# A change to a kernel

A Trainium2 kernel in raw Bass. Each change is traced through the code before it is run; then its result is given, and at the end why.

## The inputs

From the reference program:

~~~python
kernel_name = 'mk_recurrent_d2_jaxref_r8_53f242'
~~~

The reference program's inputs, by name, type and shape:

~~~text
L0_attn_x: float32 [8, 512, 128]
L0_attn_Wq: float32 [2, 128, 128]
L0_attn_Wk: float32 [128, 128]
L0_attn_Wv: float32 [128, 128]
L0_attn_Wo: float32 [128, 256]
L0_ffn_router_w: float32 [8, 128]
L0_ffn_w1_w: float32 [8, 512, 128]
L0_ffn_w1_b: float32 [8, 512]
L0_ffn_w2_w: float32 [8, 128, 512]
L0_ffn_w2_b: float32 [8, 128]
L0_ffn_wg_w: float32 [8, 512, 128]
L0_ffn_wg_b: float32 [8, 512]
L1_attn_conv_w: float32 [128, 7]
L1_attn_norm1_w: float32 [128]
L1_attn_norm2_w: float32 [128]
L1_attn_Wdecay: float32 [128, 128]
L1_attn_bdecay: float32 [128]
L1_attn_Wgate: float32 [128, 128]
L1_attn_bgate: float32 [128]
L1_attn_state_scale: float32 []
L1_attn_Wk: float32 [128, 32]
L1_attn_M: float32 [32, 32]
L1_attn_Wmem: float32 [32, 128]
L1_attn_mem_scale: float32 []
L1_attn_Wc: float32 [384, 128]
L1_attn_bc: float32 [128]
L1_attn_Wup: float32 [128, 512]
L1_attn_Wg: float32 [128, 512]
L1_attn_Wdown: float32 [512, 128]
L1_ffn_weight: float32 [128, 128]
L1_ffn_aux_weight1: float32 [128, 128]
L1_ffn_aux_weight2: float32 [128, 128]
L1_ffn_bias: float32 [128]
~~~

## The kernel

This version passes the check below. Parts that the changes do not touch are left out, as marked.

~~~python
from contextlib import ExitStack
import numpy as np
import concourse.bass as bass
from concourse import mybir
F32 = mybir.dt.float32
BF16 = mybir.dt.bfloat16
U32 = mybir.dt.uint32
I32 = mybir.dt.int32
ALU = mybir.AluOpType
ACT = mybir.ActivationFunctionType
AX = mybir.AxisListType
P = 128
NSEQ, SEQ = 8, 512
TPS = SEQ // P
NT = NSEQ * TPS
E, F = 8, 512
FC = F // P
TAPS = 7
PAD = TAPS - 1
SLOT_TILES = 2 * NT + E - 1
SLOTS = SLOT_TILES * P
ROW = P + 2
# ... lines 23 to 33 left out
SCAT_BURST = 4
# ... lines 35 to 40 left out
KEPT = 4
# ... lines 42 to 52 left out
def build(nc, t, out):
    ctx = ExitStack()
    with ctx:
        def sb(name, shape, dt=F32):
            return ctx.enter_context(nc.sbuf_tensor(name, shape, dt))
        def sem(name):
            return ctx.enter_context(nc.semaphore(name))
        X = sb("X", [P, NT, P])
        XR = sb("XR", [P, NT, ROW])
        XN = XR[:, :, 0:P]
# ... lines 63 to 88 left out
        TAPW = sb("TAPW", [P, TAPS - KEPT, P])
# ... lines 90 to 93 left out
        CHN = sb("CHN", [P, 3, P])
# ... lines 95 to 193 left out
        TAPX = free[-1].rearrange("p (j d) -> p j d", j=KEPT)
# ... lines 195 to 211 left out
        HP1 = W2E[:].rearrange("p e c d -> p (e c d)")[:, 0:PAD + SEQ]
        CUM = W2E[:].rearrange("p e c d -> p (e c d)")[:, 2 * SEQ:3 * SEQ + 1]
        MIXL = W2E[:].rearrange("p e c d -> p (e c d)")[:, 4 * SEQ:5 * SEQ]
        Y0 = XR[:].rearrange("p n d -> p (n d)")[:, 0:NT * P].rearrange("p (n d) -> p n d", d=P)
        Y1 = XNT[:].rearrange("p (n d) -> p n d", d=P)
        B = [ctx.enter_context(nc.psum_tensor(f"bank{i}", [P, 512], F32)) for i in range(8)]
        slots_x = nc.dram_tensor("slots_x", [SLOTS, ROW], F32, kind="Internal").ap()
        rows_y = nc.dram_tensor("rows_y", [2 * TOKENS + FILL * P, P], F32, kind="Internal").ap()
        ident = CST[:, C_ID:C_ID + P]
        identb = BFC[:, 0, :]
        maskb = BFC[:, 1, :]
        lowb = BFC[:, 2, :]
        rows_in = [sem(f"rows_in{b}") for b in range(NSEQ)]
        ld_first = sem("ld_first")
        ld_const = sem("ld_const")
        ld_attn = sem("ld_attn")
        ld_moe = sem("ld_moe")
        ld_l1 = sem("ld_l1")
        dve_own = sem("dve_own")
        pool_own = sem("pool_own")
        prep = sem("prep")
        one_set = sem("one_set")
        a_st = sem("a_st")
        a_mv = sem("a_mv")
        a_rstd = sem("a_rstd")
        a_nmr = sem("a_nmr")
        a_ve = sem("a_ve")
        a_xn = sem("a_xn")
        a_tr = sem("a_tr")
        a_xnt = sem("a_xnt")
        a_lg = sem("a_lg")
        lg_out = sem("lg_out")
        r_own = sem("r_own")
        r_scan = sem("r_scan")
        r_top = sem("r_top")
        r_mask = sem("r_mask")
        vo_done = sem("vo_done")
        cvo_done = sem("cvo_done")
        r_sh = sem("r_sh")
        r_exp = sem("r_exp")
        r_m = sem("r_m")
        r_cnt = sem("r_cnt")
        r_cnt_out = sem("r_cnt_out")
        r_gate0 = sem("r_gate0")
        r_gate1 = sem("r_gate1")
        a_xn2 = sem("a_xn2")
        ld_up = sem("ld_up")
        r_slot = sem("r_slot")
# ... lines 260 to 266 stand in the diff
        qk_done = sem("qk_done")
        s_full = sem("s_full")
        max_done = sem("max_done")
        exp_done = sem("exp_done")
        rd_done = sem("rd_done")
        t_done = sem("t_done")
        pt_done = sem("pt_done")
        pv_done = sem("pv_done")
        o0_done = sem("o0_done")
        o_done = sem("o_done")
        c_ld = [sem(f"c_ld{u}") for u in range(2)]
        dst_set = sem("dst_set")
        c_sum = sem("c_sum")
        w_ld = [sem(f"w_ld{q}") for q in range(WBUFS)]
        c_wu = sem("c_wu")
        tags_ld = sem("tags_ld")
        c_xt = sem("c_xt")
        c_g = sem("c_g")
        c_h = sem("c_h")
        c_gelu = sem("c_gelu")
        c_ht = sem("c_ht")
        c_y = sem("c_y")
        c_yo = sem("c_yo")
# ... lines 290 to 295 stand in the diff
        d_mo, d_g0, d_sg, d_x1, d_mv, d_xn, d_tr, d_xnt, d_ht = (
            sem(n) for n in ("d_mo", "d_g0", "d_sg", "d_x1", "d_mv", "d_xn", "d_tr", "d_xnt", "d_ht"))
        d_dg, d_td, d_tg, d_cum, d_w, d_v, d_sta, d_comb, d_taps, d_mix, d_sq, d_ss, d_sse, d_rs, d_bc, d_h2 = (
            sem(n) for n in ("d_dg", "d_td", "d_tg", "d_cum", "d_w", "d_v", "d_sta", "d_comb", "d_taps", "d_mix",
                             "d_sq", "d_ss", "d_sse", "d_rs", "d_bc", "d_h2"))
        d_f1, d_fg, d_g, d_u, d_sil, d_uu, d_dn, d_s, d_of, d_ot, d_out, d_st = (
            sem(n) for n in ("d_f1", "d_fg", "d_g", "d_u", "d_sil", "d_uu", "d_dn", "d_s", "d_of", "d_ot", "d_out",
                             "d_st"))
        d_own = sem("d_own")
        d_xp, d_ve, d_vv, d_r1, d_hs, d_trh, d_da, d_gp, d_u1 = (
            sem(n) for n in ("d_xp", "d_ve", "d_vv", "d_r1", "d_hs", "d_trh", "d_da", "d_gp", "d_u1"))
        d_th = sem("d_th")
        d_loc0 = sem("d_loc0")
        d_loc = sem("d_loc")
        d_rr, d_dg0 = sem("d_rr"), sem("d_dg0")
        d_dec = sem("d_dec")
        d_zero = sem("d_zero")
        d_act = sem("d_act")
        d_mg = sem("d_mg")
        d_mt = sem("d_mt")
        d_xm = sem("d_xm")
        d_nmr = sem("d_nmr")
        block = ctx.enter_context(nc.Block())
        def locals_done(b):
            return (LOCAL - 1) * b
        def half_tiles(half):
            return slice(NT - TPS + half * TPS // 2, NT - TPS + (half + 1) * TPS // 2)
        WIDE = [P, NT, E]
        def by_expert(v):
            return v.rearrange("p (n e) -> p n e", e=E)
        numbers = CST[:, None, C_EXN:C_EXN + E].broadcast_to(WIDE)
        def on_vector(b):
            return 2 if b in (2, 5, 7) else 1
        LAST_DOWN, LAST_BACK = (7, 4), (5, 6)
        def mixed(b):
            return MIXL if b == NSEQ - 1 else MIX
        def roots_bank(b):
            return 0 if b == NSEQ - 1 else 7
        def back_bank(b):
            return 1 if b == NSEQ - 2 else 5
        def half_cols(half):
            return slice(half * SEQ // 2, (half + 1) * SEQ // 2)
        N_CONST, N_ATTN, N_MOE, N_L1, N_UP = 1, 4, 3 + 2 * E, 6, 3
        x_in = t["x"].rearrange("(b i p) d -> b p i d", b=NSEQ, p=P)
        out_r = out.rearrange("(n p) d -> p n d", p=P)
        slots_x_t = slots_x.rearrange("(j p) d -> p j d", p=P)
        slots_x_b = slots_x.rearrange("(n r) d -> r n d", r=BLK)
        rows_y_t = rows_y[0:2 * TOKENS, :].rearrange("(k n p) d -> p k n d", k=2, p=P)
        @block.sync
        def _(sp):
# ... lines 346 to 349 left out
                    sp.dma_start(ROUT[:], t["router"]).then_inc(ld_first, 16)
                if b == 3:
                    sp.dma_start(CST[:, P:], t["consts"][:, P:]).then_inc(ld_const, 16)
            for name, dst, count in (("wqk", WQK, ld_attn), ("wqs", WQS, ld_attn), ("rope", ROPE, ld_attn),
                                     ("vo", VO, ld_attn), ("vec", VEC, ld_l1), ("w3", W3, ld_l1), ("wmt", WMT, ld_l1)):
                sp.dma_start(dst[:], t[name]).then_inc(count, 16)
            sp.dma_start(MWK[:, 0:32], t["m"]).then_inc(ld_l1, 16)
            sp.dma_start(MWK[:, 32:], t["wkt"]).then_inc(ld_l1, 16)
            sp.dma_start(SCL[:], t["scl"].partition_broadcast(P)).then_inc(ld_l1, 16)
            sp.wait_ge(zero_set, 2)
            for n in range(8):
                first, end = FILL * n, min(FILL * (n + 1), SLOT_TILES)
                sp.dma_start(slots_x[first * P:end * P, :].rearrange("(p j) d -> p j d", p=P),
                             ZERO[:, 0:end - first, :]).then_inc(zero_out, 16)
            sp.dma_start(BGT[:], t["bg"]).then_inc(ld_moe, 16)
            sp.dma_start(B1T[:], t["b1"]).then_inc(ld_moe, 16)
            expert = sp.alloc_register("sp_expert")
            def load_expert(j, q):
                sp.reg_load(expert, TEXP[0:1, bass.ds(j, 1)])
                e = sp.snap(expert, min_val=0, max_val=E - 1)
                sp.dma_start(WB[:, q:q + 1, :], t["wgu"][:, bass.ds(e, 1), 0:F]).then_inc(w_ld[q], 16)
            sp.wait_ge(r_texp, 1)
            sp.wait_ge(r_gate1, 1)
            sp.wait_ge(zero_out, 16 * 8)
            for n in range(PACE, PACE + WBUFS):
                sp.wait_ge(proj_full, n)
                load_expert(n - PACE, n - PACE)
            for e in range(E):
                sp.wait_ge(proj_full, PACE + WBUFS + e)
                sp.dma_start(SPARE[:, e, :], t["wgu"][:, e, F:2 * F]).then_inc(ld_moe, 16)
            sp.wait_ge(r_slot, 2)
            for e in range(E):
                sp.wait_ge(proj_full, PACE + WBUFS + E + e // 2)
                sp.dma_start(W2E[:, e, :, :], t["w2"][:, e, :, :]).then_inc(ld_moe, 16)
            sp.wait_ge(proj_full, 4 * NB)
            sp.dma_start(B2E[:], t["b2"].partition_broadcast(P)).then_inc(ld_moe, 16)
            sp.dma_start(WUP[:], t["wup"]).then_inc(ld_up, 16)
            sp.dma_start(WGT[:], t["wgt"]).then_inc(ld_up, 16)
            sp.dma_start(WDN[:], t["wdn"]).then_inc(ld_up, 16)
            def load_tiles(j, u, n):
                for k in range(P // BLK):
                    sp.dma_start(XG[u][k * BLK:(k + 1) * BLK, 0:n * P].rearrange("r (i c) -> r i c", c=BLK),
                                 slots_x_b[:, bass.ds(j * (P // BLK), n * (P // BLK)), k * BLK:(k + 1) * BLK]
                                 ).then_inc(c_ld[u], 16)
            def c_step(j, q, tiles=2, load=True):
                if q % 2 and tiles:
                    sp.wait_ge(c_xt, j + 1)
                    load_tiles(j + 3, q // 2, tiles)
# ... lines 398 to 404 stand in the diff
            sp.wait_ge(tags_ld, 16)
            sp.dma_start(TAGS[:, TAGS_FIRST:, :], slots_x_t[:, TAGS_FIRST:, P:ROW]).then_inc(tags_ld, 16)
            for j in range(WBUFS):
                c_step(j, j)
            with sp.Fori(1, C_ROUNDS) as i:
                for q in range(WBUFS):
                    c_step(i * WBUFS + q, q)
            for j in range(C_ROUNDS * WBUFS, SLOT_TILES - 3):
                c_step(j, j % WBUFS, min(2, SLOT_TILES - 3 - j), load=j + WBUFS < SLOT_TILES)
            for u in range(2):
                sp.wait_ge(c_st[u], 16 * stores(u))
            for b in range(NSEQ):
                for k, y in ((0, Y0), (1, Y1)):
                    sp.dma_start(y[:, b * TPS:(b + 1) * TPS, :], rows_y_t[:, k, b * TPS:(b + 1) * TPS, :]
                                 ).then_inc(rows_in[b], 16)
            with sp.Fori(0, NSEQ - 1) as b:
                sp.wait_ge(d_out, b + 1)
                sp.dma_start(out_r[:, bass.ds(b * TPS, TPS), :], X[:, bass.ds(b * TPS, TPS), :]).then_inc(d_st, 16)
            for half in range(2):
                sp.wait_ge(d_out, NSEQ + half)
                sp.dma_start(out_r[:, half_tiles(half), :], X[:, half_tiles(half), :]).then_inc(d_st, 16)
            sp.wait_ge(d_st, 16 * (NSEQ + 1))
        @block.gpsimd
        def _(pool):
            pool.memset(ONB[:], 1.0).then_inc(one_set, 1)
            pool.memset(HALF[:], -0.5).then_inc(pool_own, 1)
            pool.memset(ONES[:], 1.0).then_inc(prep, 1)
            pool.memset(ZERO, 0.0).then_inc(zero_set, 1)
            def roots(b):
                tiles = slice(b * TPS, (b + 1) * TPS)
                pool.wait_ge(a_ve, b + 1)
                pool.wait_ge(pool_own, 1)
                pool.tensor_tensor(RSTD[:, tiles], VE[:, tiles], HALF[:, tiles], ALU.pow).then_inc(a_rstd, 1)
            routed = [0]
            def link(ins):
                routed[0] += 1
                ins.then_inc(r_own, 1)
                pool.wait_ge(r_own, routed[0])
            def turned_half(part):
                pool.wait_ge(proj_free, part + 1)
                pool.tensor_tensor(QT[0][part], RT[part % 2][0], RT[part % 2][1], ALU.subtract).then_inc(qk_done, 1)
            def slots(k):
                picked = PIC[:, k, :]
                link(pool.tensor_tensor(picked, POS.rearrange("p n e -> p (n e)"), OH[:, k, :], ALU.mult))
                four = PIC4.rearrange("p (n e) -> p n e", e=E // 2)
                two = PIC2.rearrange("p (n e) -> p n e", e=E // 4)
                each = by_expert(picked)
                link(pool.tensor_tensor(four, each[:, :, 0:4], each[:, :, 4:8], ALU.add))
                link(pool.tensor_tensor(two, four[:, :, 0:2], four[:, :, 2:4], ALU.add))
                link(pool.tensor_tensor(SLF[:, k, :, None], two[:, :, 0:1], two[:, :, 1:2], ALU.add))
                pool.tensor_copy(SLOT[:, k, :], SLF[:, k, :]).then_inc(r_slot, 1)
            for b in range(NSEQ):
                roots(b)
                if b == 4:
                    pool.wait_ge(ld_const, 16 * N_CONST)
                    pool.wait_ge(zero_set, 1)
                    pool.tensor_copy(ZERO[:, :, P:P + 1], CST[:, C_PAD:C_PAD + FILL, None]).then_inc(zero_set, 1)
            pool.tensor_copy(BFC[:].rearrange("p a b -> p (a b)"), CST[:, 0:3 * P]).then_inc(prep, 1)
            for part in range(3):
                turned_half(part)
            pool.wait_ge(lg_out, 1)
            pool.wait_ge(r_top, 2)
            pool.tensor_tensor(DIF, TOP[:, 1, :], TOP[:, 0, :], ALU.subtract).then_inc(r_sh, 1)
            pool.tensor_tensor(SH, LGS, TOP[:, 0, :, None].broadcast_to(WIDE), ALU.subtract).then_inc(r_sh, 1)
            pool.wait_ge(ld_l1, 16 * N_L1)
            pool.tensor_scalar(WST[:], W3[:, 3, :], SCL[:, 0:1], 0.5, ALU.mult, ALU.mult).then_inc(w_ready, 1)
            pool.tensor_scalar(HB[:], VEC[:, V_BDEC:V_BGATE + 1], 0.5, None, ALU.mult).then_inc(w_ready, 1)
            pool.wait_ge(r_cnt_out, 1)
            pool.wait_ge(r_scan, 1)
            link(pool.tensor_tensor(POS, LOWER, EXB[:, :, 0:NT].rearrange("p e n -> p n e"), ALU.add))
            slots(0)
            pool.wait_ge(a_xn, NSEQ)
            pool.wait_ge(a_xn2, NSEQ)
            pool.wait_ge(a_tr, NSEQ)
            pool.wait_ge(r_exp, 1)
            pool.wait_ge(r_gate0, 1)
            pool.tensor_tensor(GATE[1], DIF, GATE[0], ALU.mult).then_inc(r_gate1, 1)
            pool.tensor_copy(XR[:, :, P:], TAG[:, 0, :, :]).then_inc(tagged, 1)
# ... lines 483 to 522 stand in the diff
            def c_send(j, q):
                pool.wait_ge(c_yo, j + 1)
                pool.indirect_dma_start(
                    out=rows_y, out_offset=bass.IndirectOffsetOnAxis(ap=DST[:, j:j + 1], axis=0),
                    in_=YO[q % 2][:], in_offset=None).then_inc(c_st[q % 2], 16)
            rows_of(0, TAGS_FIRST, 1)
            rows_of(TAGS_FIRST, SLOT_TILES, 2)
            pool.wait_ge(dst_set, 2)
            for j in range(SLOT_TILES):
                c_send(j, j % WBUFS)
            pool.wait_ge(c_y, SLOT_TILES)
            def front(b):
                tiles = slice(b * TPS, (b + 1) * TPS)
                pool.wait_ge(d_g0, b + 1)
                pool.tensor_tensor(Y0[:, tiles, :], Y0[:, tiles, :], SA[:, tiles, :], ALU.mult).then_inc(d_sg, 1)
            def add_x(b):
                tiles = slice(b * TPS, (b + 1) * TPS)
                pool.wait_ge(d_sg, b + 1)
                pool.tensor_tensor(X[:, tiles, :], X[:, tiles, :], Y0[:, tiles, :], ALU.add).then_inc(d_xp, 1)
            def scales(b):
                pool.wait_ge(d_vv, b + 1)
                if b >= 2:
                    pool.wait_ge(d_xn, b)
                    pool.wait_ge(d_hs, b)
                if b == 0:
                    pool.tensor_tensor(RV0[:, TPS:], VV0[:, TPS:], HALF[:, 0:TPS], ALU.pow).then_inc(d_rr, 1)
                    pool.tensor_tensor(RV0[:, 0:TPS], VV0[:, 0:TPS], HALF[:, 0:TPS], ALU.pow).then_inc(d_r1, 1)
                    return
                pool.tensor_tensor(RV1, VV1, HALF[:, 0:2 * TPS], ALU.pow).then_inc(d_r1, 1)
            def update_gated(b):
                pool.wait_ge(d_gp, b + 1)
                pool.wait_ge(d_ht, b + 1)
                pool.tensor_tensor(GTE, GTE, HP1[:, PAD:], ALU.mult).then_inc(d_u1, 1)
            def update(b):
                pool.wait_ge(d_w, b + 1)
                pool.wait_ge(d_u1, b + 1)
                pool.tensor_tensor(GTE, GTE, CLP, ALU.mult).then_inc(d_v, 1)
            def gate_out(b):
                pool.wait_ge(d_s, b + 1)
                pool.wait_ge(d_fg, b + 1)
                pool.tensor_tensor(OF, OF, G1, ALU.mult).then_inc(d_of, 1)
            def rms(b):
                pool.wait_ge(d_sse, b + 1)
                pool.tensor_tensor(RS, SSE, HALF[:, 0:TPS], ALU.pow).then_inc(d_rs, 1)
            def both(b):
                tiles = slice(b * TPS, (b + 1) * TPS)
                pool.wait_ge(rows_in[b], 16 * 3)
                pool.tensor_tensor(Y0[:, tiles, :], Y0[:, tiles, :], Y1[:, tiles, :], ALU.add).then_inc(d_mo, 1)
            pool.memset(CUM[:, 0:1], 1.0).then_inc(d_zero, 1)
            pool.memset(HP1[:, 0:PAD], 0.0).then_inc(d_zero, 1)
# ... lines 573 to 605 left out
        def _(pe):
# ... lines 607 to 730 left out
            def composite(step):
# ... lines 732 to 736 left out
                if step == 1:
                    pe.wait_ge(w_c1, 1)
                    pe.wait_ge(w_d1, 1)
                    pe.matmul(B[7][0:32, P:2 * P], MWK[:, 0:32], CHN[0:32, 0, :], start=True, stop=True
                              ).then_inc(w_t2, 1)
                    pe.matmul(B[7][:, 0:P], W3[:, 7, :], CHN[:, 2, :], start=True, stop=True).then_inc(w_f2, 1)
                if step == 2:
                    pe.wait_ge(w_c2, 1)
                    pe.wait_ge(w_gf, 1)
                    pe.matmul(B[7][:, 2 * P:3 * P], MWK[:, 32:], CHN[0:32, 1, :], start=True, stop=True
# ... lines 747 to 833 left out
            def d_gates(b):
# ... lines 835 to 842 left out
                def gate():
                    pe.matmul(B[3][:], W3[:, 1, :], HP1[:, PAD:], start=True, stop=True).then_inc(d_dg, 1)
                def decay():
                    pe.matmul(B[2][:], W3[:, 0, :], HP1[:, PAD:], start=True, stop=True).then_inc(d_dg0, 1)
# ... lines 847 to 852 left out
            def d_first_conv():
                pe.wait_ge(w_am, TAPS)
                for j in range(TAPS):
                    if j == KEPT:
                        d_turn(0)
                    tap = TAPX[:, j, :] if j < KEPT else TAPW[:, j - KEPT, :]
                    mm = pe.matmul(B[4][:], tap, HP1[:, j:j + SEQ], start=(j == 0), stop=False)
                mm.then_inc(d_taps, 1)
            def d_conv(b):
                pe.wait_ge(d_mix, b)
                for j in range(LOCAL, TAPS):
                    pe.matmul(B[4][:], TAPW[:, j - KEPT, :], HP1[:, j:j + SEQ], start=(j == LOCAL), stop=False)
# ... lines 865 to 924 left out
            def d_down(b, c):
                pe.wait_ge(d_uu, FC * b + (c + 1))
                mm = pe.matmul(B[7][:], WDN[:, c, :], UU[:, c, :], start=(c == 0), stop=(c == FC - 1))
                if c == FC - 1:
                    mm.then_inc(d_dn, 1)
            def d_back(b):
                pe.wait_ge(d_of, b + 1)
                pe.wait_ge(d_sil, FC * b + FC)
                for i in range(TPS):
                    mm = pe.transpose(B[back_bank(b)][:, i * P:(i + 1) * P], OF[:, i * P:(i + 1) * P], ident)
                mm.then_inc(d_ot, 1)
            def d_step(b, first=False, last=False):
                if not first and not last:
                    d_conv_end(b)
                if not last:
                    d_state(b)
                    d_turn_scaled(b + 1)
                    d_ffn1(b)
                    if not first:
                        d_back(b - 1)
                    d_squares(b)
                    d_gates(b + 1)
                    d_roots(b)
                    d_turn(b + 1)
                    d_conv(b + 1)
                else:
                    d_squares(b)
                    d_ffn1(b)
                    keep_warm(3, 2)
                    d_back(b - 1)
                    d_roots(b)
                    keep_warm(3, 4)
                d_up(b, 0)
                d_up(b, 1, last)
                d_up(b, 2)
                down = d_last_down if last else (lambda c: d_down(b, c))
                down(0)
                d_up(b, 3)
                down(1)
                if last:
                    d_mixed_back()
                if b == NSEQ - 2:
                    d_conv_end(b + 1)
                    d_state(b + 1)
                down(2)
                down(3)
            pe.wait_ge(c_ht, SLOT_TILES)
# ... lines 972 to 978 stand in the diff
            pe.wait_ge(pt_done, NS * NSEQ)
            pe.wait_ge(o_done, TPS * NSEQ)
            d_turn_scaled(0)
            keep_warm(5, 3)
            d_gates(0)
            d_first_conv()
            d_step(0, first=True)
            for b in range(1, NSEQ - 1):
                d_step(b)
            d_step(NSEQ - 1, last=True)
            d_last_back(0)
            d_last_back(1)
        @block.vector
        def _(dve):
            own = [0]
            def link(ins):
                own[0] += 1
                ins.then_inc(dve_own, 1)
                dve.wait_ge(dve_own, own[0])
            def stats(b):
                dve.wait_ge(rows_in[b], 16)
                for n in range(b * TPS, (b + 1) * TPS):
                    s = dve.bn_stats(ST[:, n, :], X[:, n, :])
                s.then_inc(a_st, 1)
            def moments(b):
                dve.wait_ge(a_st, b + 1)
                for n in range(b * TPS, (b + 1) * TPS):
                    s = dve.bn_aggr(MV[:, n, :], ST[:, n, :])
                s.then_inc(a_mv, 1)
            def radicand(b):
                tiles = slice(b * TPS, (b + 1) * TPS)
                dve.wait_ge(a_mv, b + 1)
                dve.tensor_scalar(VE[:, tiles], MV[:, tiles, 1], LN_EPS, None, ALU.add).then_inc(a_ve, 1)
            def spread(b):
                tiles = slice(b * TPS, (b + 1) * TPS)
                dve.wait_ge(a_rstd, b + 1)
                dve.scalar_tensor_tensor(out=NMR[:, tiles], in0=MV[:, tiles, 0], scalar=-1.0, in1=RSTD[:, tiles],
                                         op0=ALU.mult, op1=ALU.mult).then_inc(a_nmr, 1)
            def normalise(b):
                dve.wait_ge(a_rstd, b + 1)
                for n in range(b * TPS, b * TPS + on_vector(b)):
                    s = dve.tensor_scalar(XN[:, n, :], X[:, n, :], MV[:, n, 0:1], RSTD[:, n:n + 1], ALU.subtract,
                                          ALU.mult)
                s.then_inc(a_xn, 1)
            stats(0)
            moments(0)
            radicand(0)
# ... lines 1026 to 1044 left out
            def mark(k):
                link(dve.tensor_tensor(by_expert(OH[:, k, :]), numbers, IXF[:, k, :, None].broadcast_to(WIDE),
                                       ALU.is_equal))
                if k == 0:
                    dve.scalar_tensor_tensor(out=LG2, in0=by_expert(OH[:, 0, :]), scalar=BELOW,
                                             in1=LGS, op0=ALU.mult, op1=ALU.add
                                             ).then_inc(r_mask, 1)
                    dve.wait_ge(r_mask, 1)
                else:
                    dve.tensor_tensor(MB, OH[:, 0, :], OH[:, 1, :], ALU.add).then_inc(r_m, 1)
            def offsets():
                dve.wait_ge(r_cnt_out, 1)
                link(dve.tensor_reduce(SUMT, TOTS[:, :, 1:], AX.X, ALU.add))
                link(dve.tensor_scalar(REM, SUMT, (P - 1) / 2, ULP_IS_P, ALU.add, ALU.add))
                link(dve.tensor_scalar(TCN, REM, ULP_IS_P, None, ALU.subtract))
                dve.wait_ge(prep, 3)
                link(dve.tensor_tensor_scan(CTL, ONES, TCN, 0.0, ALU.mult, ALU.add))
                link(dve.tensor_tensor(TOTS[:, :, 0], CTL, TCN, ALU.subtract))
                dve.tensor_tensor_scan(EXB.rearrange("p e n -> p (e n)"),
                                       CST[:, C_RESET:C_RESET + E * (NT + 1)],
                                       TOTS.rearrange("p e n -> p (e n)"), 0.0, ALU.mult, ALU.add).then_inc(r_scan, 1)
            def gates():
                dve.wait_ge(r_exp, 1)
                link(dve.tensor_reduce(SUME, SH, AX.X, ALU.add))
                dve.reciprocal(GATE[0], SUME).then_inc(r_gate0, 1)
            def experts(part):
# ... lines 1071 to 1074 left out
                if part == 1:
                    link(dve.tensor_reduce(TEF, CM2, AX.X, ALU.add))
# ... lines 1077 to 1096 left out
            def rope_end(b, u, part):
# ... lines 1098 to 1104 left out
                dve.tensor_tensor(QT[u][part], first, second, ALU.add).then_inc(qk_done, 1)
            def combine(b, c):
# ... lines 1107 to 1112 left out
                dve.scalar_tensor_tensor(out=SA[:, bass.ds(b * TPS + i, 1), :].rearrange("p a d -> p (a d)"), in0=reg,
                                         scalar=RD[:, k:k + 1], in1=O0[c], op0=ALU.mult, op1=ALU.add
# ... lines 1115 to 1170 left out
            def c_out(j, q, e):
                u = q % 2
                dve.wait_ge(c_y, j + 1)
                dve.tensor_tensor(YB[u][:, None, :], B[5 + u][:, None, 0:P], B2E[:, bass.ds(e, 1), :], ALU.add
# ... lines 1175 to 1189 left out
            def c_step(j, q, last=False):
# ... lines 1191 to 1199 left out
                for c in range(FC):
                    dve.wait_ge(c_gelu, FC * j + (c + 1))
                    s = dve.scalar_tensor_tensor(out=HT[u][:, c, :], in0=B[3 + u][:, c * P:(c + 1) * P],
                                                 scalar=B1T[:, bass.ds(e, 1), c], in1=ZB[u][:, c, :], op0=ALU.add,
# ... lines 1204 to 1228 left out
            def d_early_gate(b):
                dve.wait_ge(d_th, b + 1)
                y = Y0[:, tiles(b), :]
                dve.scalar_tensor_tensor(out=y, in0=SIL[:, b, :].rearrange("p (i d) -> p i d", d=P), scalar=1.0, in1=y,
                                         op0=ALU.add, op1=ALU.mult).then_inc(d_g0, 1)
            def d_first_both():
                dve.wait_ge(rows_in[0], 16 * 3)
                dve.tensor_tensor(Y0[:, 0:TPS, :], Y0[:, 0:TPS, :], Y1[:, 0:TPS, :], ALU.add).then_inc(d_mo, 1)
# ... lines 1237 to 1239 left out
            def d_first_gate():
                dve.wait_ge(d_th, 1)
                dve.wait_ge(d_sg, 1)
                dve.scalar_tensor_tensor(out=Y0[:, 0:TPS, :], in0=SIL[:, 0, :].rearrange("p (i d) -> p i d", d=P),
                                         scalar=1.0, in1=SA[:, 0:TPS, :], op0=ALU.add, op1=ALU.mult).then_inc(d_g0, 1)
# ... lines 1245 to 1257 left out
            def d_first_gated():
                dve.wait_ge(d_gp, 1)
                dve.wait_ge(d_ht, 1)
                dve.tensor_tensor(GTE, GTE, HP1[:, PAD:], ALU.mult).then_inc(d_u1, 1)
# ... lines 1262 to 1265 left out
            def d_add_x(b):
                dve.wait_ge(d_sg, b + 1)
                dve.scalar_tensor_tensor(out=X[:, tiles(b), :], in0=Y0[:, tiles(b), :], scalar=0.5,
                                         in1=X[:, tiles(b), :], op0=ALU.mult, op1=ALU.add).then_inc(d_x1, 1)
# ... lines 1270 to 1279 left out
            def d_radicands(b, mv=MV1, vv=VV1):
                var = mv[:, :, 1]
                dve.wait_ge(d_mv, b + 1)
                dve.scalar_tensor_tensor(out=vv[:, 0:TPS], in0=var, scalar=LN_EPS, in1=var, op0=ALU.add, op1=ALU.max
                                         ).then_inc(d_ve, 1)
                dve.wait_ge(d_ve, b + 1)
                dve.scalar_tensor_tensor(out=vv[:, TPS:], in0=vv[:, 0:TPS], scalar=RMS_EPS, in1=var, op0=ALU.mult,
                                         op1=ALU.add).then_inc(d_vv, 1)
# ... lines 1288 to 1306 left out
            def d_cumulate(b):
                dve.wait_ge(d_dec, b + 1)
                dve.tensor_tensor_scan(CUM[:, 1:], DEC, ZERO1, 1.0, ALU.mult, ALU.add).then_inc(d_cum, 1)
# ... lines 1310 to 1314 left out
            def d_scan(b):
# ... lines 1316 to 1318 left out
                dve.tensor_tensor_scan(STA, GTE, DEC, 0.0, ALU.add, ALU.mult).then_inc(d_sta, 1)
            def d_mixed(b):
# ... lines 1321 to 1324 left out
                dve.scalar_tensor_tensor(out=mixed(b), in0=B[4][:], scalar=VEC[:, V_BC:V_BC + 1], in1=XNT1, op0=ALU.add,
                                         op1=ALU.add).then_inc(d_mix, 1)
            def d_meansq(b):
# ... lines 1328 to 1330 left out
                dve.tensor_scalar(SSE, B[roots_bank(b)][:, 0:TPS], RMS_EPS, None, ALU.add).then_inc(d_sse, 1)
            def d_local(b, j):
# ... lines 1333 to 1335 left out
                dve.scalar_tensor_tensor(out=LOC, in0=HP1[:, j:j + SEQ], scalar=VEC[:, V_CONV + j:V_CONV + j + 1],
                                         in1=LOC, op0=ALU.mult, op1=ALU.add).then_inc(d_loc, 1)
# ... lines 1338 to 1352 left out
            def d_mixed_add():
                last = slice(NT - TPS, NT)
                dve.wait_ge(d_mt, 1)
                dve.tensor_tensor(X[:, last, :], X[:, last, :], B[1][:].rearrange("p (i d) -> p i d", d=P), ALU.add
# ... lines 1357 to 1362 left out
            def d_last_add(half):
# ... lines 1364 to 1366 left out
                dve.tensor_tensor(x, x, B[LAST_BACK[half]][:, half_cols(half)].rearrange("p (i d) -> p i d", d=P), ALU.add
                                  ).then_inc(d_out, 1)
            def d_sum(b):
# ... lines 1370 to 1372 left out
                dve.tensor_tensor(OF, B[7][:], MIX, ALU.add).then_inc(d_s, 1)
            def d_add(b):
                dve.wait_ge(d_ot, b + 1)
                dve.tensor_tensor(X[:, tiles(b), :], X[:, tiles(b), :], B[back_bank(b)][:].rearrange("p (i d) -> p i d", d=P),
                                  ALU.add).then_inc(d_out, 1)
# ... lines 1378 to 1458 left out
        def _(act):
# ... lines 1460 to 1474 left out
            def composite(step):
                if step == 0:
# ... lines 1477 to 1479 left out
                    act.activation(CHN[0:32, 0, :], B[7][0:32, 0:P], ACT.Copy).then_inc(w_c1, 1)
                    act.activation(CHN[:, 2, :], B[7][:, 3 * P:4 * P], ACT.Copy).then_inc(w_d1, 1)
                if step == 1:
                    act.wait_ge(w_t2, 1)
                    act.wait_ge(w_f2, 1)
                    act.activation(CHN[0:32, 1, :], B[7][0:32, P:2 * P], ACT.Copy).then_inc(w_c2, 1)
                    act.activation(GF[:], B[7][:, 0:P], ACT.Copy).then_inc(w_gf, 1)
                if step == 2:
                    act.wait_ge(w_t3, 1)
                    act.activation(CHN[:, 0, :], B[7][:, 2 * P:3 * P], ACT.Copy, scale=SCL[:, 1:2]).then_inc(w_c3, 1)
# ... lines 1490 to 1527 left out
                               ).then_inc(pt_done, 1)
            def head0(b, c):
                k = {0: 0, 1: 1, 2: 4, 3: 5}[c]
                n = NS * b + k
                act.wait_ge(pv_done, n + 1)
                act.wait_ge(rd_done, n + 1)
                reg = B[6 + k % 2][:, 0:P]
                act.activation(O0[c], reg, ACT.Copy, scale=RD[:, k:k + 1]).then_inc(o0_done, 1)
            def attend(b, u, first=False, last=False):
                for k in range(NS):
                    if k in (3, 4):
                        head0(b, k - 3)
                    if k == 7:
                        head0(b, 2)
                    if k == 0 and not first:
                        head0(b - 1, 3)
                    exponent(b, k)
                    if not (first and k == 0):
                        turned(b if k else b - 1, (k - 1) % NS)
                    if isinstance(b, int) and b == 0:
                        if k == 2:
                            counted()
                        if k == 3:
                            exponents()
                        if k >= 4 and k - 4 + KEPT < TAPS:
                            j = k - 4 + KEPT
                            act.activation(TAPW[:, k - 4, :], W3[:, 2, :], ACT.Copy,
                                           scale=VEC[:, V_CONV + j:V_CONV + j + 1]).then_inc(w_am, 1)
                    if last:
                        if k == 4:
                            d_tanh(0)
                        if k == 6:
                            d_tanh(1)
                if not last:
                    values(b + 1, 1 - u)
            def finish(b):
                turned(b, NS - 1)
                head0(b, 3)
                bring_table(ACT.Gelu if b < NSEQ - 1 else ACT.Silu)
            def counted():
                act.wait_ge(r_cnt, 1)
                act.activation(TOTS[:, :, 1:], B[1][:, NT * E:2 * NT * E].rearrange("p (n e) -> p e n", e=E), ACT.Copy)
                act.activation(LOWER.rearrange("p n e -> p (n e)"), B[1][:, 0:NT * E], ACT.Copy).then_inc(r_cnt_out, 1)
            def exponents():
                act.wait_ge(r_sh, 2)
                act.activation(SH, SH, ACT.Exp)
                act.activation(DIF, DIF, ACT.Exp).then_inc(r_exp, 1)
            attend(0, 0, first=True)
# ... lines 1576 to 1582 stand in the diff
                    act.wait_ge(c_h, j - 1)
                act.activation(WU[:, u:u + 1, :], SPARE[:, bass.ds(e, 1), :], ACT.Copy).then_inc(c_wu, 1)
            def c_gelu_of(j, u, e):
                act.wait_ge(c_g, j + 1)
                if not (isinstance(j, int) and j < 2):
                    act.wait_ge(c_ht, j - 1)
                for c in range(FC):
                    act.activation(ZB[u][:, c, :], B[1 + u][:, c * P:(c + 1) * P], ACT.Gelu,
                                   bias=BGT[:, bass.ds(e, 1), c]).then_inc(c_gelu, 1)
            e_next, e_this = (act.alloc_register(f"act_expert_{n}") for n in ("next", "this"))
            def c_step(j, q, last=False):
                e = act.snap(e_this, min_val=0, max_val=E - 1)
                if not last:
                    act.reg_load(e_next, TEXP[0:1, bass.ds(j + 1, 1)])
                    c_up_weights(j + 1, 1 - q % 2, act.snap(e_next, min_val=0, max_val=E - 1))
                c_gelu_of(j, q % 2, e)
                if not last:
                    act.reg_mov(e_this, e_next)
            act.wait_ge(ld_moe, 16 * N_MOE)
            act.wait_ge(pv_done, NS * NB)
            act.wait_ge(o_done, TPS * NB)
            act.wait_ge(r_texp, 1)
            act.reg_load(e_this, TEXP[0:1, 0:1])
            c_up_weights(0, 0, act.snap(e_this, min_val=0, max_val=E - 1))
            for j in range(WBUFS):
                c_step(j, j)
            with act.Fori(1, C_ROUNDS) as i:
                for q in range(WBUFS):
                    c_step(i * WBUFS + q, q)
            for j in range(C_ROUNDS * WBUFS, SLOT_TILES):
                c_step(j, j % WBUFS, last=j == SLOT_TILES - 1)
            bring_table(ACT.Exp)
            act.wait_ge(c_wu, SLOT_TILES)
            for j in range(KEPT):
                act.activation(TAPX[:, j, :], W3[:, 2, :], ACT.Copy, scale=VEC[:, V_CONV + j:V_CONV + j + 1]
                               ).then_inc(w_am, 1)
            def d_front2(b):
                if isinstance(b, int) and b == 2:
                    act.wait_ge(d_g0, 2)
                act.wait_ge(d_mo, b + 1)
                y = Y0[:, bass.ds(b * TPS, TPS), :]
                act.activation(y, y, ACT.Silu).then_inc(d_g0, 1)
            def d_tanh(b):
                act.wait_ge(d_mo, b + 1)
                act.activation(SIL[:, b, :], Y0[:, b * TPS:(b + 1) * TPS, :].rearrange("p i d -> p (i d)"), ACT.Tanh,
                               scale=0.5).then_inc(d_th, 1)
            def d_turned(b):
                act.wait_ge(d_trh, b + 1)
# ... lines 1631 to 1634 left out
                act.activation(HP1[:, PAD:], B[1][:], ACT.Copy, scale=VEC[:, V_N1:V_N1 + 1]).then_inc(d_ht, 1)
# ... lines 1636 to 1682 left out
                    act.wait_ge(d_tr, b)
                act.wait_ge(d_trh, b)
                act.wait_ge(d_nmr, b + 1)
                for i in range(TPS):
                    x = X[:, bass.ds(b * TPS + i, 1), :].rearrange("p a d -> p (a d)")
                    s = act.activation(HS1[:, i, :], x, ACT.Identity, bias=NMRS[:, i:i + 1], scale=RRMS[:, i:i + 1])
                s.then_inc(d_hs, 1)
            def d_square(b):
                act.wait_ge(d_mix, b + 1)
                if not (isinstance(b, int) and b == 0):
                    act.wait_ge(d_ss, b)
                act.activation(SQR, mixed(b), ACT.Square).then_inc(d_sq, 1)
            def d_gate1(b):
                act.wait_ge(d_f1, b + 1)
                if not (isinstance(b, int) and b == 0):
                    act.wait_ge(d_of, b)
                act.activation(G1, B[6][:], ACT.Tanh, bias=VEC[:, V_BF:V_BF + 1]).then_inc(d_act, 1)
            def d_gate1_silu(b):
                act.wait_ge(d_act, b + 1)
                act.activation(G1, G1, ACT.Silu).then_inc(d_fg, 1)
            def d_silu(b, c):
                n = FC * b + c
                act.wait_ge(d_g, n + 1)
                if not (isinstance(n, int) and n < 2):
                    act.wait_ge(d_uu, n - 1)
                act.activation(SIL[:, c % 2, :], B[5 - 3 * (c % 2)][:], ACT.Silu).then_inc(d_sil, 1)
            def d_step(b, first=False, more=True, front=True, last=False):
                d_square(b)
                if not last:
                    d_turned(b + 1)
                    d_local0(b + 1)
                d_gate1(b)
                if not last:
                    d_gates(b + 1)
                    d_xturned(b + 1)
                if first:
                    d_front2(3)
                d_silu(b, 0)
                d_gate1_silu(b)
                d_silu(b, 1)
                if front:
                    d_scaled(b + 2)
                d_silu(b, 2)
                d_silu(b, 3)
                if front:
                    d_normal(b + 2)
                if more:
# ... lines 1730 to 1736 stand in the diff
            act.wait_ge(d_zero, 4)
            d_turned(0)
            d_first_normal(0, 2)
            d_decay_tanh(0)
            d_decay_affine(0)
            d_gate_tanh(0)
            d_gate_affine(0)
            d_first_normal(2, TPS)
            d_scaled(1)
            d_xturned(0)
            d_normal(1)
            d_step(0, first=True)
            for b in range(1, NSEQ - 4):
                d_step(b)
            for b in range(NSEQ - 4, NSEQ - 2):
                d_step(b, more=False)
            d_step(NSEQ - 2, more=False, front=False)
            d_step(NSEQ - 1, more=False, front=False, last=True)
_PAIRS_APART = np.concatenate([np.arange(0, P, 2), np.arange(1, P, 2)])
def _rope_tables():
    theta = (np.float32(10000.0) ** (np.float32(-2.0) * np.arange(0, P, 2, dtype=np.float32) / np.float32(P)))
    ang = np.arange(SEQ, dtype=np.float32)[None, :] * np.tile(theta.astype(np.float32), 2)[:, None]
    sign = np.where(np.arange(P) < P // 2, 1.0, -1.0).astype(np.float32)[:, None]
    cos, sin = np.cos(ang), np.sin(ang) * sign
    scale = np.float32(P ** -0.5)
    return np.ascontiguousarray(np.stack([cos, sin, cos * scale, sin * scale], axis=1).astype(np.float32))
def _constants():
    c = np.zeros((P, C_ALL), np.float32)
    r = np.arange(P)
    c[:, C_ID:C_ID + P] = np.eye(P)
    c[:, C_MASK:C_MASK + P] = np.where(r[None, :] > r[:, None], -1e30, 0.0)
    c[:, C_LOW:C_LOW + P] = r[:, None] < r[None, :]
    c[:, C_RESET:C_RESET + E * (NT + 1)] = np.arange(E * (NT + 1)) % (NT + 1) != 0
    c[:, C_TILE:C_TILE + SLOT_TILES] = P * np.arange(SLOT_TILES)
    tags = np.zeros((P, 2, NT, 2), np.float32)
    tags[:, :, :, 0] = TOKENS * np.arange(2)[None, :, None] + P * np.arange(NT)[None, None, :] + r[:, None, None]
    c[:, C_TAG:C_TAG + 4 * NT] = tags.reshape(P, 4 * NT)
    c[:, C_EXN:C_EXN + E] = np.arange(E) - E
    c[:, C_PAD:C_PAD + FILL] = 2 * TOKENS + P * np.arange(FILL)[None, :] + r[:, None]
    return c
def kernel(**inputs):
    import concourse.bacc as bacc
    from concourse.bass_utils import run_bass_kernel_spmd
    a = {k: np.asarray(v) for k, v in inputs.items()}
    def cont(x):
        return np.ascontiguousarray(x)
    wq, wk = a["L0_attn_Wq"], a["L0_attn_Wk"]
# ... lines 1784 to 1819 left out
~~~

## The check

Each version is built for the chip and then run in the instruction-level simulator with its race detector on. The run must end, and the outputs must be finite and agree with the reference within bounds. A version can fail by a data race, a semaphore race, a deadlock, NaN or inf, wrong values, a read of memory that it has not written, or a refusal by the build. The simulator fills memory that was never written with NaN and refuses most reads of bytes that still belong to an earlier tile.

## Change 1, to the kernel above

~~~diff
--- before.py
+++ after.py
@@ -260,7 +260,7 @@
         r_texp = sem("r_texp")
         zero_set = sem("zero_set")
         zero_out = sem("zero_out")
-        scat = sem("scat")
+        scat = [sem(f"scat{u}") for u in range(2)]
         tagged = sem("tagged")
         proj_full = sem("proj_full")
         proj_free = sem("proj_free")
@@ -290,6 +290,7 @@
         c_st = [sem("c_st0"), sem("c_st1")]
         w_t1, w_c1, w_t2, w_c2, w_t3, w_c3, w_f1, w_d1, w_f2, w_ready = (
             sem(n) for n in ("w_t1", "w_c1", "w_t2", "w_c2", "w_t3", "w_c3", "w_f1", "w_d1", "w_f2", "w_ready"))
+        w_tap = sem("w_tap")
         w_am = sem("w_am")
         w_gf = sem("w_gf")
         table_used = sem("table_used")
@@ -398,7 +399,8 @@
                 if load:
                     sp.wait_ge(c_g, j + 1)
                     load_expert(j + WBUFS, q)
-            sp.wait_ge(scat, 16 * 2 * NT)
+            for u in range(2):
+                sp.wait_ge(scat[u], 16 * NT)
             load_tiles(0, 0, 2)
             sp.dma_start(TAGS[:, 0:TAGS_FIRST, :], slots_x_t[:, 0:TAGS_FIRST, P:ROW]).then_inc(tags_ld, 16)
             load_tiles(2, 1, 2)
@@ -483,40 +485,42 @@
             pool.wait_ge(r_gate1, 1)
             pool.wait_ge(zero_out, 16 * 8)
             pool.wait_ge(r_slot, 1)
-            out_rows = [0]
-            def send_rows(k, group):
+            def send_rows(k, group, u):
                 for n in range(group * SCAT_BURST, (group + 1) * SCAT_BURST):
                     pool.indirect_dma_start(
                         out=slots_x, out_offset=bass.IndirectOffsetOnAxis(ap=SLOT[:, k, n:n + 1], axis=0),
-                        in_=XR[:, n, :], in_offset=None).then_inc(scat, 16)
-                    out_rows[0] += 1
-            def landed():
-                pool.wait_ge(scat, 16 * out_rows[0])
+                        in_=XR[:, n, :], in_offset=None).then_inc(scat[u], 16)
+            def landed(u, bursts, but=0):
+                pool.wait_ge(scat[u], 16 * (bursts * SCAT_BURST - but))
             def second_tags(group):
                 tiles = slice(group * SCAT_BURST, (group + 1) * SCAT_BURST)
                 pool.tensor_copy(XR[:, tiles, P:], TAG[:, 1, tiles, :]).then_inc(tagged, 1)
             pool.wait_ge(tagged, 1)
             for group in range(0, NT // SCAT_BURST, 2):
-                send_rows(0, group)
+                if group:
+                    landed(1, group, but=1)
+                send_rows(0, group, 0)
                 if group == 0:
                     slots(1)
-                landed()
-                send_rows(0, group + 1)
+                landed(0, group + 1, but=1)
+                send_rows(0, group + 1, 1)
+                landed(0, group + 1)
                 second_tags(group)
-                landed()
                 pool.wait_ge(tagged, group + 2)
                 if group == 0:
                     pool.wait_ge(r_slot, 2)
-                send_rows(1, group)
+                landed(1, group + 1, but=1)
+                send_rows(1, group, 0)
+                landed(1, group + 1)
                 second_tags(group + 1)
-                landed()
                 pool.wait_ge(tagged, group + 3)
-                send_rows(1, group + 1)
-                landed()
-            pool.wait_ge(scat, 16 * 2 * NT)
+                landed(0, group + 2, but=1)
+                send_rows(1, group + 1, 1)
+            for u in range(2):
+                landed(u, NT // SCAT_BURST)
             pool.wait_ge(w_c3, 1)
             pool.wait_ge(w_am, TAPS - KEPT)
-            pool.tensor_tensor(TAPW[:, PAD - KEPT, :], TAPW[:, PAD - KEPT, :], CHN[:, 0, :], ALU.add).then_inc(w_ready, 1)
+            pool.tensor_tensor(TAPW[:, PAD - KEPT, :], TAPW[:, PAD - KEPT, :], CHN[:, 0, :], ALU.add).then_inc(w_tap, 1)
             def rows_of(first, end, part):
                 pool.wait_ge(tags_ld, 16 * part)
                 pool.tensor_copy(DST[:, first:end], TAGS[:, first:end, 0]).then_inc(dst_set, 1)
@@ -972,7 +976,8 @@
             attend(NB, NB % 2, first=True, last=True)
             finish(NB)
             pe.wait_ge(ld_up, 16 * N_UP)
-            pe.wait_ge(w_ready, 3)
+            pe.wait_ge(w_ready, 2)
+            pe.wait_ge(w_tap, 1)
             pe.wait_ge(prep, 3)
             pe.wait_ge(exp_done, NS * NSEQ)
             keep_warm(3, 8)
@@ -1576,7 +1581,7 @@
             for i in range(NB // 2):
                 attend(i * 2 + 1, 1)
                 attend(i * 2 + 2, 0)
-            act.wait_ge(w_ready, 3)
+            act.wait_ge(w_ready, 2)
             finish(NB - 1)
             def c_up_weights(j, u, e):
                 if not (isinstance(j, int) and j < 2):
@@ -1730,7 +1735,6 @@
                     d_front2(b + 4)
             act.wait_ge(c_ht, SLOT_TILES)
             act.wait_ge(c_y, SLOT_TILES)
-            act.wait_ge(w_ready, 3)
             attend(NB, NB % 2, first=True, last=True)
             finish(NB)
             d_front2(2)
~~~

### Trace

1. The diff, hunk by hunk.
   - `scat` becomes two semaphores, `scat0` and `scat1`.
   - A semaphore `w_tap` is added.
   - SP waits on both halves at `16 * NT`, instead of one at `16 * 2 * NT`.
   - Pool: `send_rows` takes `u`, and `landed(u, bursts, but=0)` replaces the running total. Bursts read `XR` and `SLOT` and scatter into `slots_x`; `second_tags` writes the tag columns of `XR`. The `TAPW` add now increments `w_tap`.
   - PE waits `w_ready` 2 and `w_tap` 1.
   - ACT waits `w_ready` 2 before `finish(NB - 1)`.
   - ACT loses `act.wait_ge(w_ready, 3)` before the last `attend`.

2. Totals. NT = 8 * 4 = 32 and SCAT_BURST = 4, so `group` takes 0, 2, ..., 14 over NT // 4 = 8 and therefore stops at 6: groups 0, 2, 4, 6. Each trip sends two bursts on u=0 and two on u=1. Four trips give 8 bursts, 32 DMAs and 512 per semaphore. SP waits for `16 * NT` = 512 on each, and Pool's closing `landed(u, 8)` is 16 * 32 = 512. The counts agree, so SP's first `load_tiles` still follows every scatter.

3. First trip, group 0.
   - `send_rows(0, 0, 0)`: scat0 will reach 64. `slots(1)` runs.
   - `landed(0, 1, but=1)` waits scat0 >= 48.
   - `send_rows(0, 1, 1)`: scat1 will reach 64.
   - `landed(0, 1)` waits 64, then `second_tags(0)` writes XR tiles 0..3.
   - `landed(1, 1, but=1)` waits scat1 >= 48; `send_rows(1, 0, 0)` takes scat0 towards 128.
   - `landed(1, 1)` waits 64, then `second_tags(1)` writes tiles 4..7.
   - `landed(0, 2, but=1)` waits 112; `send_rows(1, 1, 1)` takes scat1 towards 128.
   No wait asks for more than has been issued, so no deadlock here.

4. Middle and last trips. At group 2, `landed(1, 2, but=1)` is 112 of 128. Then scat0 goes to 192, is waited at 176 and later at 192; scat1 goes to 192, is waited at 176 and 192; scat0 goes to 256 and is waited at 240. At group 6, scat0 is waited at 432 and 448 of 448, then scat1 likewise, then scat0 at 496 of 512. The final waits are 512. All are reachable.

5. Does `second_tags` overwrite tags that a scatter still reads? For tiles 0..3 the reader is the first burst on u=0; `landed(0, group + 1)` requires every increment issued on scat0 so far, since the second u=0 burst is sent only afterwards. For tiles 4..7 `landed(1, group + 1)` is likewise the full total on scat1. At group 2 the full wait of 192 also covers the straggler left from group 0. The data is protected by full counts.

6. Do new tags precede their scatter? `second_tags(0)` increments `tagged` to 2 and `pool.wait_ge(tagged, group + 2)` follows; `second_tags(1)` makes 3 and the wait is 3. At group 2 the values 4 and 5 match. The reads are ordered. `pool.wait_ge(r_slot, 2)` still stands before the first k=1 burst.

7. Does overlap of bursts in `slots_x` add a race? Four scatters already ran together in one burst without order, to rows distinct by construction of the slots. Now one unfinished DMA can stand beside the next four. The rows remain distinct, and the zero fill is finished by `zero_out`. No value changes from this.

8. Are the partial waits themselves determinate? `landed(0, 1, but=1)` asks for 48 with four DMAs of 16 outstanding on scat0. The Trainium skill's DMA page states that descriptors of separate DMAs are not ordered in completion, that each SWDGE DMA, as Pool's are, posts 16 separate increments from independent engines, and that a wait on a shared semaphore can pass through a later DMA's early increments. So 48 can be met by any three of four DMAs, or by portions of all four. Does a line order them? Between the four `indirect_dma_start` calls in `send_rows` there is no wait; the loop merely issues. Splitting into u=0 and u=1 keeps other bursts away but leaves the four of one burst on one semaphore.

9. The partial value protects no bytes, since step 5 used full waits. The check, however, names as a failure a wait that different increments can meet, irrespective of data. The value 48 is exactly such a wait on the first trip, and 112, 176 and so on repeat it. These printed DMA waits elsewhere ask for everything issued: `zero_out` at 128, SP's `tags_ld` at 16 before its second load, and `rows_in` at 48. The old `landed()` also asked for all issued. Whether the detector regards completions from one Pool queue as ordered is not printed; the Trainium skill says they are not.

10. The `w_ready` hunks. `WST` and `HB` give `w_ready` 2, the printed increments; the `TAPW` add gives `w_tap` 1. PE, the reader of `TAPW`, waits for both before `d_first_conv`. ACT's waits drop to 2, covering `HB` and `WST`. The ACT wait at 2 before `finish(NB - 1)` no longer depends on the scatters finishing. ACT's later printed tap writes go to `TAPX`, not to the added `TAPW` plane, and `CHN[:, 0, :]` is not rewritten in the printed lines after `w_c3`. ACT's later `w_am` increments follow `c_wu` at SLOT_TILES, far behind Pool's wait at 3 through the `c_send` chain. That hunk is sound as printed.

11. Weighing. Data hazards, totals and deadlock close. What remains is the group of `but=1` waits, which unordered DMA increments meet in different ways from the first trip on. If the detector judges each wait, it stops at `landed(0, 1, but=1)`; if it orders DMAs of one queue, the version passes. The semaphore race is the forecast.

Verdict before the run: it fails with a semaphore race (chance of passing: 38 in 100).

### Result

The version failed with a semaphore race.

~~~text
SemaphoreRace: Pool (I-514) waits for semaphore $146 scat0 >= 48, which can be met by Pool (I-493) (incremented it to 16), Pool (I-496) (incremented it to 32), Pool (I-499) (incremented it to 48) and also by Pool (I-496) (incremented it to 32), Pool (I-499) (incremented it to 48), Pool (I-502) (incremented it to 64): on hardware the wait may pass after either.
~~~

## Trying a fix

Steps 8 and 9 name this fault. Pool's `landed(0, 1, but=1)` asks 48 of `scat0` after I-493, I-496, I-499 and I-502 raise it to 64; the first three or the last three suffice. The other `but=1` waits share it. The DMA left out needs its own count.

~~~diff
--- before.py
+++ after.py
@@ -401,5 +401,5 @@
                     load_expert(j + WBUFS, q)
             for u in range(2):
-                sp.wait_ge(scat[u], 16 * NT)
+                sp.wait_ge(scat[u], 16 * 2 * (NT // SCAT_BURST) * (SCAT_BURST - 1, 1)[u])
             load_tiles(0, 0, 2)
             sp.dma_start(TAGS[:, 0:TAGS_FIRST, :], slots_x_t[:, 0:TAGS_FIRST, P:ROW]).then_inc(tags_ld, 16)
@@ -486,11 +486,18 @@
             pool.wait_ge(zero_out, 16 * 8)
             pool.wait_ge(r_slot, 1)
-            def send_rows(k, group, u):
+            out_rows = [0, 0]
+            def landed(u):
+                if out_rows[u]:
+                    pool.wait_ge(scat[u], 16 * out_rows[u])
+            def send_rows(k, group):
+                landed(0)
                 for n in range(group * SCAT_BURST, (group + 1) * SCAT_BURST):
+                    u = int(n % SCAT_BURST == SCAT_BURST - 1)
+                    if u:
+                        landed(1)
                     pool.indirect_dma_start(
                         out=slots_x, out_offset=bass.IndirectOffsetOnAxis(ap=SLOT[:, k, n:n + 1], axis=0),
                         in_=XR[:, n, :], in_offset=None).then_inc(scat[u], 16)
-            def landed(u, bursts, but=0):
-                pool.wait_ge(scat[u], 16 * (bursts * SCAT_BURST - but))
+                    out_rows[u] += 1
             def second_tags(group):
                 tiles = slice(group * SCAT_BURST, (group + 1) * SCAT_BURST)
@@ -498,25 +505,18 @@
             pool.wait_ge(tagged, 1)
             for group in range(0, NT // SCAT_BURST, 2):
-                if group:
-                    landed(1, group, but=1)
-                send_rows(0, group, 0)
+                send_rows(0, group)
                 if group == 0:
                     slots(1)
-                landed(0, group + 1, but=1)
-                send_rows(0, group + 1, 1)
-                landed(0, group + 1)
+                send_rows(0, group + 1)
                 second_tags(group)
                 pool.wait_ge(tagged, group + 2)
                 if group == 0:
                     pool.wait_ge(r_slot, 2)
-                landed(1, group + 1, but=1)
-                send_rows(1, group, 0)
-                landed(1, group + 1)
+                send_rows(1, group)
                 second_tags(group + 1)
                 pool.wait_ge(tagged, group + 3)
-                landed(0, group + 2, but=1)
-                send_rows(1, group + 1, 1)
+                send_rows(1, group + 1)
             for u in range(2):
-                landed(u, NT // SCAT_BURST)
+                landed(u)
             pool.wait_ge(w_c3, 1)
             pool.wait_ge(w_am, TAPS - KEPT)
~~~

Each burst counts three DMAs on `scat0` and its last on `scat1`. Every Pool wait asks for all issued on its semaphore, while the previous burst's last may overlap the next three. Before `second_tags`, the new burst has waited for both parts of the old one. SP's totals become 768 and 256. No semaphore is added. The risk is a fault that the early stop hid, in the overlap or the `w_ready` hunks. Chance of passing: 86 in 100.

The patched version passed the check.

The run confirms that counting each burst's first three DMAs and its last apart leaves no wait open to two sets; the patched version was not run on a chip. The patch cures the fault. It gives up overlap of a burst's fourth DMA with the previous burst's last. The forecast's "Every Pool wait asks for all issued on its semaphore" holds of the `scat` waits; `w_am` is awaited at 3 of 7. The `w_ready` hunks passed, but no run tested them alone.

## Why change 1 failed

One wait must not be satisfiable by different sets of increments. The message states that rule, and the Trainium skill's DMA page gives its ground: separate DMAs finish unordered, and a shared semaphore can fill from a later one. Before the change, `landed()` waited for `16 * out_rows[0]`, everything issued.

On a chip the data would be safe: `landed(0, group + 1)` and `landed(1, group + 1)` wait for full counts before each `second_tags`, and 512 on each semaphore precedes SP's reads. The partial waits only pace, so on the printed lines only the checker objects. No run tests whether the descriptor rings need that pacing.

The trace in hindsight. The forecast was right. Step 8 decided it and step 9 tied it to the check; the totals 48, 112, 176, 432, 496 and 512 recount correctly.

Step 7 is false in "one unfinished DMA can stand beside the next four": 48 of 64 leaves 16 increments missing, and these may be spread over all four DMAs, as step 8 itself says. Step 10 is false in "ACT's waits drop to 2": one drops to 2, the other, before the last `attend`, is deleted. Step 2 is false in "`group` takes 0, 2, ..., 14": `range(0, NT // SCAT_BURST, 2)` gives only 0, 2, 4 and 6, as the same sentence ends by saying. Step 8 is false from group 2 on in "keeps other bursts away": `send_rows(0, 2, 0)` follows a wait for only 112 of the 128 on `scat0`, so a straggler of the earlier burst can share that semaphore with the new four, and another can be left on `scat1`.

The result settles step 9's doubt for this wait: the checker does not treat the increments that one Pool queue's DMAs make on `scat0` as ordered. Step 10's soundness verdict rests on printed lines only; the patched version keeps those changes and passed with them.

To carry over. When a change lets a wait accept fewer than all DMA increments issued on a shared semaphore, check whether more than one set of DMAs can supply the count, even where the bytes are guarded by full waits elsewhere. An increment that the wait does not count is safe if it is ordered after the wait, or after the increments that the wait counts; the fourth DMA of a burst here is ordered after neither.
